# A change to a kernel

A Trainium2 kernel in raw Bass. Each change is traced through the code before it is run; then its result is given, and at the end why.

## The inputs

The reference program's inputs, by name, type and shape:

~~~text
x: float32 [2, 1024, 256]
ctx_1024: float32 [2, 77, 256]
mask_Bx1xS2_if1: int32 [2, 1, 77]
L0_attn_w_attn: float32 [256, 768]
L0_attn_b_attn: float32 [768]
L0_attn_w_proj: float32 [256, 256]
L0_attn_b_proj: float32 [256]
L0_xattn_Wq: float32 [256, 256]
L0_xattn_bq: float32 [256]
L0_xattn_Wk: float32 [256, 256]
L0_xattn_bk: float32 [256]
L0_xattn_Wv: float32 [256, 256]
L0_xattn_bv: float32 [256]
L0_xattn_Wo: float32 [256, 256]
L0_xattn_bo: float32 [256]
L0_ffn_centroids: float32 [8, 256]
L0_ffn_ln_g: float32 [8, 256]
L0_ffn_ln_b: float32 [8, 256]
L0_ffn_w1: float32 [8, 1024, 256]
L0_ffn_b1: float32 [8, 1024]
L0_ffn_w2: float32 [8, 256, 1024]
L0_ffn_b2: float32 [8, 256]
L1_attn_W_qkv: float32 [256, 3072]
L1_attn_b_qkv: float32 [3072]
L1_attn_W_out: float32 [1024, 256]
L1_attn_b_out: float32 [256]
L1_xattn_w_q: float32 [256, 256]
L1_xattn_b_q: float32 [256]
L1_xattn_w_k: float32 [256, 256]
L1_xattn_b_k: float32 [256]
L1_xattn_w_v: float32 [256, 256]
L1_xattn_b_v: float32 [256]
L1_xattn_w_o: float32 [256, 256]
L1_xattn_b_o: float32 [256]
L1_ffn_ln1_w: float32 [256]
L1_ffn_ln2_w: float32 [256]
L1_ffn_wq: float32 [256, 256]
L1_ffn_wk: float32 [256, 256]
L1_ffn_wv: float32 [256, 256]
L1_ffn_wo: float32 [256, 256]
L1_ffn_gate_w: float32 [8, 256]
L1_ffn_w1: float32 [8, 512, 256]
L1_ffn_w2: float32 [8, 256, 512]
L1_ffn_w3: float32 [8, 512, 256]
~~~

## The kernel

This version passes the check below. Parts that the changes do not touch are left out, as marked.

~~~python
import numpy as np
import concourse.bass as bass
from concourse import mybir
from contextlib import ExitStack
F32 = mybir.dt.float32
BF16 = mybir.dt.bfloat16
I32 = mybir.dt.int32
ALU = mybir.AluOpType
ACT = mybir.ActivationFunctionType
AX = mybir.AxisListType
B, S, D = 2, 1024, 256
T = B * S
P = 128
NT = T // P
KD = D // P
C = 256
NC = T // C
CT = C // P
SC = 77
HEADS = 16
E = 8
R = 256
# ... lines 23 to 52 left out
def wait(eng, sem, value):
    if not isinstance(value, int) or value > 0:
        eng.wait_ge(sem, value)
def zero_products(pe, G, bank, n):
    for _ in range(n):
        pe.matmul(bank, G["zerosb"][:, 0:P], G["zerosb"][:], start=True, stop=True)
class ResidualBias:
    def __init__(self, st, G, bias):
        self.X, self.bias = G["X"], bias
        self.rows, self.loaded = st.sb("bias", [P, 1, D]), st.sem("bias_loaded")
    def load(self, pool):
        pool.dma_start(self.rows[:, 0, :], self.bias.partition_broadcast(P)).then_inc(self.loaded, 16)
    def add(self, pool):
# ... lines 66 to 68 left out
class Stage:
# ... lines 70 to 78 left out
    def sb(self, name, shape, dt=F32):
        return self.ctx.enter_context(self.nc.sbuf_tensor(f"{self.name}_{name}", shape, dt))
    def ps(self, name, shape, dt=F32):
        return self.ctx.enter_context(self.nc.psum_tensor(f"{self.name}_{name}", shape, dt))
    def sem(self, name):
        self.sems.append(self.nc.alloc_semaphore(name=f"{self.name}_{name}"))
        return self.sems[-1]
    def block(self):
        return self.nc.Block()
class TokenWeights:
    def __init__(self, nc, G, tag, *, wo=None, wf=None, bf=None, fscale=None, wv=None, bv=None, gate=None, ln2=None,
                 rope=False):
        self.nc, self.G, self.tag, self.given = nc, G, tag, dict(wo=wo, wf=wf, bf=bf, fscale=fscale, wv=wv, bv=bv,
                                                                 gate=gate, ln2=ln2)
# ... lines 93 to 96 left out
    def __enter__(self):
        self.home = Stage(self.nc, self.tag + "w")
        sb, given = self.home.sb, self.given
# ... lines 100 to 104 left out
        def rows(name):
            w = given[name]
            return tile(name, [P, w.shape[0] // P, w.shape[1]], lambda t: t[:], w.rearrange("(k p) n -> p k n", p=P))
        def per_part(name):
# ... lines 109 to 125 left out
    def load(self, eng):
        for dst, src in self.loads:
            eng.dma_start(dst, src).then_inc(self.loaded, 16)
class ContextWeights:
# ... lines 130 to 133 left out
        sb, (ctxT, mask, layers) = self.home.sb, self.given
# ... lines 135 to 147 left out
    def load(self, eng):
        for dst, src in self.loads:
            eng.dma_start(dst, src).then_inc(self.loaded, 16)
def setup_stage(nc, G, x, context, weights):
    with Stage(nc, "init") as st:
        filled, shaped, done = st.sem("filled"), st.sem("shaped"), st.sem("done")
        mS = st.sb("maskS", [P, P])
        mT = st.sb("maskT", [P, P])
        counted = st.sem("counted")
# ... lines 157 to 163 stand in the diff
            def _(sp):
                context.load(sp)
                sp.dma_start(G["X"][:], x.rearrange("(t p) d -> p t d", p=P)).then_inc(G["x_loaded"], 16)
                weights.load(sp)
            @block.gpsimd
            def _(pool):
# ... lines 170 to 175 left out
                def select(t, view, pattern, base, mult, op, fill):
                    pool.affine_select(out=view, in_=view, compare_op=op, fill=fill, base=base,
                                       pattern=pattern, channel_multiplier=mult).then_inc(shaped, 1)
                select(None, G["ident"][:], [[-1, P]], 0, 1, ALU.not_equal, 1.0)
                select(None, mS[:], [[-1, P]], 0, 1, ALU.is_ge, NEG)
                select(None, mT[:], [[1, P]], 0, -1, ALU.is_ge, NEG)
                select(None, G["sel16"][:].rearrange("p (a r) -> p a r", r=32), [[-32, 4], [0, 32]], -16, 1,
# ... lines 183 to 189 stand in the diff
                dve.tensor_copy(G["identb"][:], G["ident"][:])
                dve.tensor_copy(G["maskS"][:], mS[:])
# ... lines 192 to 195 left out
                dve.memset(G["zerosb"][:], 0.0)
                for n, name in enumerate(whole_numbers):
# ... lines 198 to 204 stand in the diff
    v_parts = max(1, v_cols // 512)
    n_rows_units = CT * v_parts if v_cols else (CT if "gate" in has else 0)
# ... lines 207 to 214 left out
    with Stage(nc, tag) as st:
# ... lines 216 to 219 left out
        w_ld, n_loads = weights.loaded, weights.n
# ... lines 221 to 243 left out
        if HPG:
            vst = [st.sb(f"v{p}", [P, HPG // heads_group, CT, heads_group, hd + 1]) for p in range(2)]
        psY = [st.ps(f"psY{p}", [P, CT, D]) for p in range(2)]
        psX = [st.ps(f"psX{p}", [P, CT, KD, P]) for p in range(2)]
# ... lines 248 to 253 stand in the diff
        pu_ready, act_free, dve_free = st.sem("proj_ready"), st.sem("proj_free_act"), st.sem("proj_free_dve")
        keep_y = norm in ("ln_ln", "ln_rms")
# ... lines 256 to 261 left out
            z = xn if norm == "rms" else [st.sb(f"z{p}", [P, CT, D]) for p in range(2)]
# ... lines 263 to 301 left out
        def store_last(eng, which):
            if which == 0 and v_cols:
                eng.wait_ge(dve_free, NC * sum(dve_frees))
# ... lines 305 to 310 left out
        def all_stored(eng, last):
            for p in range(2):
                if NS:
                    eng.wait_ge(f_out[p], (NC // 2 - (last and p == LAST % 2)) * max(1, NS) * store_per_use)
                if v_cols:
                    eng.wait_ge(v_out[p], (NC // 2 - (last and p == LAST % 2)) * 16)
        with st.block() as block:
            @block.sync
            def _(sp):
                def step(front, back):
                    if front and attn is not None:
                        c, p, r = front
                        wait(sp, y_ready, c - 1)
                        sp.dma_start(ot[p][:], attn[:, c * C:(c + 1) * C].rearrange("(k p) t -> p k t", p=P)
                                     ).then_inc(o_ld[p], 16)
                    if not back:
                        for dst, src, sem in later_loads:
                            sp.dma_start(dst, src).then_inc(sem, 16)
# ... lines 329 to 335 stand in the diff
                    c, p, r = chunk(LAST)
                    sp.wait_ge(xn_ready if norm == "rms" else z_ready, NC)
                    sp.dma_start(rows_out[c * C:(c + 1) * C, :].rearrange("(t p) d -> p t d", p=P), z[p][:]
# ... lines 339 to 344 left out
            def _(pool):
                if rows_out is not None:
                    def step(front, back):
# ... lines 348 to 350 left out
                        pool.wait_ge(xn_ready if norm == "rms" else z_ready, c + 1)
# ... lines 352 to 354 left out
                    for p in range(2):
                        pool.wait_ge(z_out[p], (NC // 2 - p) * 16)
                    return
                if wide is not None:
# ... lines 359 to 368 left out
                    for b in range(2):
                        pool.wait_ge(fb_out[b], NC * NS // 2 * 16)
# ... lines 371 to 379 left out
            def _(pe):
# ... lines 381 to 387 left out
                def step(first, front, back):
                    if first and attn is not None:
                        c, p, r = first
                        if c == 0:
                            pe.wait_ge(w_ld, n_loads)
                        pe.wait_ge(o_ld[p], 16 * (r + 1))
                        wait(pe, y_free, c - 1)
                        for t in range(CT):
                            for k in range(kf):
                                mm = pe.matmul(psY[p][:, t, :], ot[p][:, k, t * P:(t + 1) * P], wo[:, k, :],
                                               start=(k == 0), stop=(k == kf - 1))
                        mm.then_inc(y_ready, 1)
                    if back:
                        c, p, r = back
                        if c == 0:
                            pe.wait_ge(w_ld, n_loads)
# ... lines 404 to 412 left out
                        for n, job in enumerate(jobs[:NU]):
# ... lines 414 to 416 left out
                            for k in range(KD):
                                if job[0] == "f":
                                    m = job[1]
                                    mm = pe.matmul(psP[slot][:, 0:C], wfs[:, k, m * P:(m + 1) * P], xT[p][:, k, :],
                                                   start=(k == 0), stop=(k == KD - 1))
                                elif v_cols:
                                    w = min(512, v_cols)
                                    _, t, v = job
                                    mm = pe.matmul(psP[slot][:, 0:w], xT[p][:, k, t * P:(t + 1) * P],
                                                   wvs[:, k, v * w:(v + 1) * w], start=(k == 0), stop=(k == KD - 1))
                                else:
                                    t = job[1]
                                    mm = pe.matmul(psP[slot][:, 0:E], xT[p][:, k, t * P:(t + 1) * P], wg[:, k, :],
# ... lines 430 to 441 left out
            def _(act):
# ... lines 443 to 451 left out
                def projections(middle):
# ... lines 453 to 455 left out
                    for s in range(NS):
# ... lines 457 to 473 left out
                        for i, u in enumerate(us):
# ... lines 475 to 478 left out
                            ins = act.activation(fo[b][:, i, :], psP[slot][:, 0:C], form, bias=bias)
                            if wide is None:
                                ins = act.activation(parts[b][:, i, 0, :], psP[slot][:, 0:C], form, bias=bias)
                            ins.then_inc(act_free, 1)
# ... lines 483 to 525 left out
            def _(dve):
# ... lines 527 to 529 left out
                if ln2s is not None:
                    dve.wait_ge(w_ld, n_loads)
                if x_loaded is not None:
                    dve.wait_ge(x_loaded, 16)
                dve.drain()
                def moments(src, rms):
                    for t in range(CT):
                        dve.bn_stats(stats[:, t, :], src(t))
                    dve.drain()
                    for t in range(CT):
                        ins = dve.bn_aggr(mv[:, t, :], stats[:, t, :])
                    if rms:
                        dve.drain()
                        dve.tensor_tensor(ms[:, :, 0:1], mv[:, :, 0:1], mv[:, :, 0:1], ALU.mult)
                        dve.drain()
                        ins = dve.tensor_tensor(ms[:, :, 1:2], ms[:, :, 0:1], mv[:, :, 1:2], ALU.add)
                    ins.then_inc(var_ready, 1)
                def inverse_root(c, q):
                    dve.wait_ge(sd_ready, c * passes + q + 1)
                    dve.reciprocal(rs[:], sd[:])
                    dve.drain()
                def row_of(c, t):
                    return resid[:, bass.ds(c * CT + t, 1), :].rearrange("p t d -> p (t d)")
                def first_moments(front):
                    c, p, r = front
                    if attn is not None:
                        rows = resid[:, bass.ds(c * CT, CT), :]
# ... lines 557 to 562 stand in the diff
                    inverse_root(c, 0)
                    wait(dve, turned, c - 1)
                    if norm == "rms":
# ... lines 566 to 568 left out
                    for t in range(CT):
                        if norm == "rms":
                            ins = dve.tensor_scalar(xn[p][:, t, :], row_of(c, t), rs[:, t, :], None, ALU.mult)
                        else:
                            ins = dve.tensor_scalar(xn[p][:, t, :], row_of(c, t), mv[:, t, 0:1], rs[:, t, :],
                                                    ALU.subtract, ALU.mult)
                    if norm == "ln":
                        ins.then_inc(xn_ready, 1)
                    elif norm == "rms":
                        dve.drain()
                        dve.tensor_tensor(xn[p][:], xn[p][:], ln2s[:].unsqueeze(1).broadcast_to([P, CT, D]), ALU.mult).then_inc(xn_ready, 1)
                    else:
                        ins.then_inc(kept_ready if norm == "ln_rms" else xn_ready, 1)
                        dve.drain()
                        moments(lambda t: xn[p][:, t, :], norm == "ln_rms")
                def normalise_again(front):
                    c, p, r = front
                    inverse_root(c, 1)
                    if norm == "ln_ln":
                        wait(dve, z_out[p], r * 16)
                        for t in range(CT):
                            ins = dve.tensor_scalar(z[p][:, t, :], xn[p][:, t, :],
                                                    mv[:, t, 0:1], rs[:, t, :], ALU.subtract, ALU.mult)
                        ins.then_inc(z_ready, 1)
                    else:
                        dve.wait_ge(y_kept, c + 1)
                        for t in range(CT):
                            ins = dve.tensor_scalar(xn[p][:, t, :], xn[p][:, t, :], rs[:, t, :], None, ALU.mult)
                        ins.then_inc(xn_ready, 1)
                def rotate(back):
                    c, p, r = back
                    if c == 0:
                        dve.wait_ge(w_ld, n_loads)
# ... lines 602 to 605 left out
                    dve.drain()
                    wait(dve, first_cast, c - 1)
                    dve.tensor_tensor(fo[p][:], straight[p][:], swapped[p][:], ALU.add).then_inc(rotated, 1)
                    dve.drain()
# ... lines 610 to 622 left out
                def values(middle):
                    c, p, r = middle
                    if c == 0:
                        dve.wait_ge(w_ld, n_loads)
# ... lines 627 to 633 left out
                    for t in range(CT):
                        for v in range(v_parts):
# ... lines 636 to 638 left out
                            if v_cols:
# ... lines 640 to 643 left out
                                if bvs is not None:
                                    dve.tensor_tensor(out, src, bvs[:, v * w:(v + 1) * w].rearrange(
                                        "p (g h r) -> p g h r", r=hd, h=heads_group), ALU.add).then_inc(dve_free, 1)
# ... lines 647 to 686 left out
        ready, stored, done = st.sem("ready"), st.sem("stored"), st.sem("done")
# ... lines 688 to 749 left out
    kt, sem = G["ctx_keys"][layer], G["ctx_loaded"][layer]
    loads = []
    for kind, parts in enumerate((CROSS_MAIN, CROSS_REST)):
# ... lines 753 to 762 left out
def cross_attention_stage(nc, G, tag, *, layer, q, o, masked, n_loads, bias, prefetch):
# ... lines 764 to 768 left out
    ROWS_K = [slice(64 * e, 64 * e + MAX_ROW) for e in range(2)]
    MAIN_K = [slice(64 * e, 64 * e + MAX_ROW + 2) for e in range(2)]
    REST_K = [slice(64 * e, 64 * e + CROSS_MAX) for e in range(2)]
    RING = 3
# ... lines 773 to 807 left out
        stored = [st.sem(f"stored{p}") for p in range(3)]
# ... lines 809 to 817 left out
        def load(eng, g, kind):
            for dst, src in loads_of(g, kind):
                eng.dma_start(dst, src).then_inc((main_ld, rest_ld)[kind][g % 4], 16)
# ... lines 821 to 1006 left out
def narrow_attention_stage(nc, G, tag, *, q, k, v, o, causal=False, bias=None, prefetch):
# ... lines 1008 to 1012 left out
    MAIN = [slice(64 * e, 64 * e + MAX_ROW) for e in range(2)]
    MAIN_MAX = [slice(64 * e, 64 * e + MAX_ROW + 2) for e in range(2)]
    RING = 4
    LAG = 3
    VC = hd + 1
# ... lines 1018 to 1022 left out
    NPER = len(periods)
# ... lines 1024 to 1042 left out
    whole = sum(cost(s) for s in stream(1))
# ... lines 1044 to 1047 left out
    CUT = NPOS
# ... lines 1049 to 1051 left out
        first = stream(g)[len(steps[0]) + 4:] if g == 0 else stream(g)[CUT:]
# ... lines 1053 to 1098 left out
        stored = [st.sem(f"stored{p}") for p in range(3)]
# ... lines 1100 to 1131 left out
                def load(g):
                    if g == 2:
                        sp.wait_ge(ones_set[1], 4)
                    wait(sp, pv_done, (g - 2) * NUG)
                    for which in range(2):
                        load_main(sp, g, which)
                    for which in range(2):
                        load_rest(sp, g, which)
# ... lines 1140 to 1391 left out
def wide_attention_stage(nc, G, tag, *, q, k, qb, kb, v, o, sums, bias, prefetch):
# ... lines 1393 to 1398 left out
    RING = QT
    NADD = 6
    added_at = (1, 1, 2, 3, 4, 4, 5, 6)
    with Stage(nc, tag) as st:
# ... lines 1403 to 1419 left out
        psR = st.ps("rows", [P, 2, 512])
# ... lines 1421 to 1434 left out
        stored = [st.sem(f"stored{w}") for w in range(2)]
        late_bias = ResidualBias(st, G, bias)
        with st.block() as block:
# ... lines 1438 to 1683 left out
            def _(dve):
# ... lines 1685 to 1687 left out
                dve.drain()
                dve.memset(G["tick"][:], 0.0).then_inc(set_up, 1)
                def maximum(piece, w, j):
                    g, p, r = piece
                    dve.wait_ge(s_ready, (2 * g + w) * ROWS + j + 1)
                    dve.tensor_reduce(mxw[:, j % 2, :, j // 2:j // 2 + 1], psR[:], AX.X, ALU.max).then_inc(s_free, 1)
                def join_maxima(piece, w):
                    dve.drain()
                    wait(dve, mt_ready, 2 * piece[0] + w)
                    dve.tensor_tensor(mx[:], mxw[:, 0], mxw[:, 1], ALU.max).then_inc(mx_ready, 1)
                def negate_max(piece, w):
# ... lines 1699 to 1704 left out
                    dve.drain()
                    dve.scalar_tensor_tensor(parts[:, 1, :], psR[0:ROWS, 0, 0:P], -1.0, parts[:, 0, :],
                                             ALU.mult, ALU.subtract).then_inc(mt_done, 1)
                def invert(u):
# ... lines 1709 to 1711 left out
                    dve.drain()
                    dve.reciprocal(inv[:], total[:]).then_inc(inv_done, 1)
                def normalize(u, w, r):
                    dve.wait_ge(rec_in, 16 * 2 * (u + 1))
                    wait(dve, stored[w], r * 16)
                    dve.wait_ge(o_copied, u + 1)
                    dve.tensor_tensor(on[w][:], osb[w][:], rec[:], ALU.mult).then_inc(o_done, 1)
# ... lines 1719 to 1749 left out
                two_halves_peeled(dve, n_groups, step)
def n_pieces(K):
# ... lines 1752 to 1758 stand in the diff
    NF = F // P
# ... lines 1760 to 1766 stand in the diff
        eq, cand, l2 = st.sb("eq", [P, NT, E]), st.sb("cand", [P, NT, E]), st.sb("l2", [P, NT, E])
        first = st.sb("first", [P, NT])
        oh = st.sb("onehot", [P, E, KN], BF16)
        before = st.sb("earlier", [P, 1 + E * KN])
        count_i, count = st.sb("count_i", [P, E], I32), st.sb("count", [P, E])
        base, delta = st.sb("base", [P, 1 + E]), st.sb("delta", [P, E])
        ge, owner, table = st.sb("ge", [P, NJ, E - 1]), st.sb("owner", [P, NJ]), st.sb("table", [1, NJ], I32)
        pos, posr = st.sb("pos", [P, E, KN]), st.sb("posr", [P, KN])
        pos_i, block_i, slot_i = (st.sb(n, [P, KN], I32) for n in ("pos_i", "block_i", "slot_i"))
        in_block = st.sb("in_block", [P, KN, NB], BF16)
        by_tile = st.sb("by_tile", [P, KN, 2, NB], BF16)
# ... lines 1778 to 1783 stand in the diff
        table_ready, blocks_ready = st.sem("table_ready"), st.sem("blocks_ready")
        tiles_ready, slots_ready = st.sem("tiles_ready"), st.sem("slots_ready")
        inverted, indices_ready = st.sem("inverted"), st.sem("indices_ready")
        xg = [st.sb(f"xg{p}", [P, RT, D]) for p in range(2)]
# ... lines 1788 to 1790 left out
        w2s = [st.sb(f"w2_{p}", [P, NF, D]) for p in range(2)]
        if affine:
            gb = [st.sb(f"gb{p}", [P, 2, KD]) for p in range(2)]
            b1s = [st.sb(f"b1_{p}", [P, NF]) for p in range(2)]
            b2s = [st.sb(f"b2_{p}", [P, RT, D]) for p in range(2)]
# ... lines 1796 to 1802 stand in the diff
        ld = [st.sem(f"loaded{p}") for p in range(2)]
        gb_ld = [st.sem(f"scales_loaded{p}") for p in range(2)]
        x_ld = [st.sem(f"rows_loaded{p}") for p in range(2)]
        turned, xT_ready = st.sem("turned"), st.sem("xT_ready")
# ... lines 1807 to 1817 stand in the diff
                def step(front, back):
                    if not front:
# ... lines 1820 to 1826 stand in the diff
                                         ).then_inc(gb_ld[p], 16)
                    pairs = [(w1s[p], w1)] + ([(w3s[p], w3)] if w3 is not None else []) + [(w2s[p], w2)]
                    for dst, src in pairs:
                        sp.dma_start(dst[:], src[bass.ds(e, 1), :, :].rearrange("e (k p) n -> p (e k) n", p=P)
                                     ).then_inc(ld[p], 16)
# ... lines 1832 to 1859 stand in the diff
                    p = j % 2
                    wait(pool, turned, j - 1)
                    for t in range(RT):
                        n = j * RT + t
# ... lines 1864 to 1883 stand in the diff
                flat = oh[:].rearrange("p e s -> p (e s)")
                pe.matmul(psU[0][:, 0:E * KN], G["lowerb"][:], flat, start=True, stop=True)
                pe.matmul(psU[1][:, 0:E * KN], G["onesb"][:], flat, start=True, stop=True).then_inc(counted, 1)
                pe.wait_ge(tiles_ready, 2)
                for s in range(KN):
                    if s % (KN // 2) == 0:
                        pe.wait_ge(slots_ready, s // (KN // 2) + 1)
# ... lines 1891 to 1896 stand in the diff
                    wait(pe, xT_ready, j - 1)
                    for t in range(RT):
                        for k in range(KD):
                            mm = pe.transpose(psX[p][:, t, k, :], xg[p][:, t, k * P:(k + 1) * P], G["ident"][:])
                    mm.then_inc(turned, 1)
                def step(front, back):
                    if back:
# ... lines 1904 to 1906 left out
                        for n in range(UP):
                            if not (isinstance(j, int) and j == 0 and n < 4):
                                pe.wait_ge(u_free, j * UP + n - 3)
                            ws = w1s if w3 is None or n % 2 == 0 else w3s
                            m = n if w3 is None else n // 2
                            for k in range(KD):
# ... lines 1913 to 1919 stand in the diff
                            for m in range(NF):
                                if t == 0 and (m == 0 or m > NF - 4):
# ... lines 1922 to 1928 stand in the diff
            @block.scalar
            def _(act):
                act.wait_ge(exp_in, 1)
# ... lines 1932 to 1937 stand in the diff
                        for m in range(NF if w3 is not None else 0):
                            act.wait_ge(u_ready, j * UP + 2 * m + 1)
                            if m >= 2:
                                act.wait_ge(u_free, j * UP + 2 * (m - 1))
                            act.activation(gate[:, m % 2, :], psU[2 * m % 4][:, 0:R], ACT.Silu).then_inc(gated, 1)
                    if front:
                        j, p, r = front
# ... lines 1945 to 1951 stand in the diff
                                ins = act.activation(dst, psX[p][:, :, k, :], ACT.Identity, scale=gb[p][:, 0, k:k + 1],
                                                     bias=gb[p][:, 1, k:k + 1])
                            else:
                                ins = act.activation(dst, psX[p][:, :, k, :], ACT.Copy)
                        ins.then_inc(xT_ready, 1)
                two_halves_odd(act, NJ, step)
            @block.vector
            def _(dve):
                def op(ins):
                    dve.drain()
                def signal(sem):
                    dve.memset(G["tick"][:], 0.0).then_inc(sem, 1)
# ... lines 1964 to 1979 left out
                dve.drain()
# ... lines 1981 to 1986 left out
                dve.wait_ge(counted, 1)
# ... lines 1988 to 2014 left out
                for half in range(2):
                    some = slice(half * KN // 2, (half + 1) * KN // 2)
                    dve.tensor_tensor(in_slot[:, some, :], G["count"][:].unsqueeze(1).broadcast_to([P, KN // 2, P]),
                                      slot_i[:, some].unsqueeze(2).broadcast_to([P, KN // 2, P]), ALU.is_equal
                                      ).then_inc(slots_ready, 1)
                dve.wait_ge(exp_out, 1)
                op(dve.tensor_scalar(first[:], ex[:], 1.0, None, ALU.add))
# ... lines 2022 to 2027 stand in the diff
                op(dve.scalar_tensor_tensor(spare[:], token[:], 0.0, G["spare"][:, K - 1, 0:NB], ALU.is_equal, ALU.mult))
# ... lines 2029 to 2035 stand in the diff
                    j, p, r = back
                    if w3 is None:
# ... lines 2038 to 2043 left out
                    else:
                        for m in range(NF):
                            dve.wait_ge(gated, j * NF + m + 1)
# ... lines 2047 to 2069 stand in the diff
    K16 = nc.dram_tensor("k16_scratch", (3, B, D, S), BF16, kind="Internal").ap()
    V16 = nc.dram_tensor("v16_scratch", (HEADS // 4, 2 * B, P, 4, 4 * 17), F32, kind="Internal").ap()
    QKW = nc.dram_tensor("qk_wide_scratch", (2048, T), F32, kind="Internal").ap()
    QKB = nc.dram_tensor("qk_wide_bf16_scratch", (2048, T), BF16, kind="Internal").ap()
    VW = nc.dram_tensor("vw_scratch", (HEADS // 2, P, NT, 2 * 65), F32, kind="Internal").ap()
    CK = [nc.dram_tensor(f"ctx_k_scratch{i}", (3, D, B * SC), BF16, kind="Internal").ap() for i in range(2)]
    CM = nc.dram_tensor("mask_scratch", (1, HEADS // 2 * B * SC), BF16, kind="Internal").ap()
    OA = nc.dram_tensor("attn_scratch", (D, T), F32, kind="Internal").ap()
# ... lines 2078 to 2084 stand in the diff
    with Stage(nc, "g") as g:
        for name in ("X", "Y"):
# ... lines 2087 to 2092 stand in the diff
        G["tiles"], G["starts"] = g.sb("tiles", [P, 2 * NT]), g.sb("starts", [P, n_pieces(2)])
        G["spare"], G["zeros"] = g.sb("spare", [P, 2, n_pieces(2) * R // P]), g.sb("zeros", [P, 2 * NT * E])
        G["zerosb"] = g.sb("zerosb", [P, 512], BF16)
# ... lines 2096 to 2100 left out
        G["weights_loaded"] = {tag: g.sem(f"weights_loaded_{tag}") for tag in ("c", "t0", "t1", "t2", "t3", "t4", "t5", "t6")}
# ... lines 2102 to 2104 left out
        with weights("t0", wf=A["wf0"], bf=A["bf0"], wv=A["wv0"], bv=A["bv0"], rope=True) as w:
# ... lines 2106 to 2109 left out
            token_stage(nc, G, "t0", w, x_loaded=G["x_loaded"], norm="ln", resid=G["X"], units=units(Q16, K16), outs=V16,
                        later_loads=ctx[0] + ctx[1])
        with weights("t1", wo=A["wo0"], wf=A["wq1"], bf=A["bq1"]) as w:
            narrow_attention_stage(nc, G, "a0", causal=True, bias=A["bo0"], prefetch=w, **a16)
            token_stage(nc, G, "t1", w, norm="ln", attn=OA, resid=G["X"], units=units(Q16))
# ... lines 2115 to 2125 stand in the diff
                                 sums=SW, bias=A["bo3"], prefetch=w)
            token_stage(nc, G, "t4", w, norm="ln", attn=OW, resid=G["X"], units=units(Q16))
        with weights("t5", wo=A["wo4"], wf=A["wf5"], fscale=A["ln1"], wv=A["wv5"]) as w:
            cross_attention_stage(nc, G, "a4", layer=1, q=Q16, o=OA, masked=False, n_loads=16 * len(ctx[1]), bias=A["bo4"],
                                  prefetch=w)
# ... lines 2131 to 2138 stand in the diff
    per_part = lambda v: c(v.reshape(-1, P).T)
    swap = np.arange(D) ^ 1
# ... lines 2141 to 2183 left out
def kernel(**inputs):
    import concourse.bacc as bacc
    from concourse.bass_utils import run_bass_kernel_spmd
    nc = bacc.Bacc("TRN2", target_bir_lowering=False, num_devices=1)
    arrays, args = {}, {}
# ... lines 2189 to 2195 stand in the diff
~~~

## The check

Each version is built for the chip and then run in the instruction-level simulator with its race detector on. The run must end, and the outputs must be finite and agree with the reference within bounds. A version can fail by a data race, a semaphore race, a deadlock, NaN or inf, wrong values, a read of memory that it has not written, or a refusal by the build. The simulator fills memory that was never written with NaN and refuses most reads of bytes that still belong to an earlier tile.

## Change 1, to the kernel above

~~~diff
--- before.py
+++ after.py
@@ -157,7 +157,7 @@
         NB = [n_pieces(k) * R // P for k in (1, 2)]
         whole_numbers = {"expert": ([[0, NT], [1, E]], -E, 0), "count": ([[1, P]], 0, 0), "part": ([[0, 1]], 0, 1),
                          "tiles": ([[P, 2 * NT]], P, 0), "starts": ([[R, n_pieces(2)]], 0, 0),
-                         "spare": ([[T, 2], [P, NB[1]]], T + P, 1)}
+                         "spare": ([[T, 2], [0, NB[1] // 2], [P, 2]], T + P, 1)}
         ints = {name: st.sb(f"{name}_i", list(G[name].shape), I32) for name in whole_numbers}
         with st.block() as block:
             @block.sync
@@ -183,7 +183,8 @@
                        ALU.not_equal, 1.0)
                 select(None, G["lower"][:], [[1, P]], 0, -1, ALU.is_gt, 0.0)
                 for name, (pattern, first, per_part) in whole_numbers.items():
-                    pool.iota(ints[name][:], pattern=pattern, base=first, channel_multiplier=per_part).then_inc(counted, 1)
+                    whole = ints[name][:].rearrange("p k (n t) -> p k n t", t=2) if name == "spare" else ints[name][:]
+                    pool.iota(whole, pattern=pattern, base=first, channel_multiplier=per_part).then_inc(counted, 1)
             @block.vector
             def _(dve):
                 dve.wait_ge(shaped, 5)
@@ -198,7 +199,8 @@
                     dve.wait_ge(counted, n + 1)
                     dve.tensor_copy(G[name][:], ints[name][:])
 def token_stage(nc, G, tag, weights, *, norm, attn=None, resid=None, units=(), wide=None, heads_group=4, hd=16, outs=None,
-                wide_b=None, x_loaded=None, rows_out=None, later_loads=()):
+                wide_b=None, x_loaded=None, rows_out=None, later_loads=(),
+                sums=None, rows_loaded=None):
     has, kf, v_cols, rope = weights.has, weights.kf, weights.v_cols, weights.rope
     n_units = len(units)
     n_rot = n_units if rope else 0
@@ -248,6 +250,7 @@
         psP = [st.ps(f"psP{p}", [P, 512]) for p in range(RP)]
         o_ld = [st.sem(f"attn_loaded{p}") for p in range(2)]
         last_out, last_parts = st.sem("last_stored"), st.sem("last_parts_ready")
+        x_stored = st.sem("x_stored")
         y_ready, y_free = st.sem("y_ready"), st.sem("y_free")
         var_ready, sd_ready = st.sem("var_ready"), st.sem("sd_ready")
         xn_ready, turned, xT_ready = st.sem("xn_ready"), st.sem("turned"), st.sem("xT_ready")
@@ -329,7 +332,15 @@
                     elif wide is not None:
                         store_sets(sp, back)
                         store_values(sp, back)
+                    elif sums is not None:
+                        c, p, r = back
+                        sp.wait_ge(y_free, c + 1)
+                        for first in (c * C, T)[:1 + (c == 0)]:
+                            sp.dma_start(sums[first:first + C, :].rearrange("(t p) d -> p t d", p=P),
+                                         G["X"][:, c * CT:(c + 1) * CT, :]).then_inc(x_stored, 16)
                 in_halves(step)
+                if sums is not None:
+                    sp.wait_ge(x_stored, 16 * (NC + 1))
                 if wide is not None:
                     all_stored(sp, False)
                 elif rows_out is not None:
@@ -557,6 +568,8 @@
                         dve.wait_ge(y_ready, c + 1)
                         dve.tensor_tensor(rows, psY[p][:], rows, ALU.add).then_inc(y_free, 1)
                         dve.drain()
+                    if rows_loaded is not None:
+                        dve.wait_ge(rows_loaded[c], 16)
                     moments(lambda t: row_of(c, t), norm == "rms")
                 def normalise(front):
                     c, p, r = front
@@ -1752,7 +1765,8 @@
     n = K * T // R + E - 1
     assert n % 2
     return n
-def moe_stage(nc, G, tag, K, rows, results, *, F, w1, w2, w3=None, b1=None, b2=None, g=None, b=None, out=None, prefetch=None):
+def moe_stage(nc, G, tag, K, rows, sums, table_of_weights, *, F, w1, w2, w3=None, b1=None, b2=None, g=None, b=None, reload=None,
+              prefetch=None):
     NJ = n_pieces(K)
     NB = NJ * R // P
     KN = K * NT
@@ -1760,7 +1774,6 @@
     RT = R // P
     UP = NF * (2 if w3 is not None else 1)
     affine = g is not None
-    QUARTER = NT // 4
     with Stage(nc, tag) as st:
         lg = G["logits"]
         top = st.sb("top", [P, K, NT])
@@ -1778,6 +1791,13 @@
         in_slot = st.sb("in_slot", [P, KN, P], BF16)
         token, spare = st.sb("token", [P, NB]), st.sb("spare", [P, NB])
         to, fro = st.sb("to", [P, NB], I32), st.sb("fro", [P, NB], I32)
+        onto, beyond = st.sb("onto", [P, NB], I32), st.sb("beyond", [P, NB], I32)
+        row_of, column_of, weight_at = (st.sb(n, [P, NB], I32) for n in ("row_of", "column_of", "weight_at"))
+        of_slot = [st.sb(f"of_slot{p}", [P, RT]) for p in range(2)]
+        weight_ready, table_stored = st.sem("weight_ready"), st.sem("table_stored")
+        slot_weights_ready = st.sem("slot_weights_ready")
+        w_ld = [st.sem(f"slot_weights_loaded{p}") for p in range(2)]
+        y_added = st.sem("y_added")
         ex, weight = st.sb("ex", [P, NT]), st.sb("weight", [P, K, NT])
         oh_ready, counted = st.sem("oh_ready"), st.sem("counted")
         exp_in, exp_out = st.sem("exp_in"), st.sem("exp_out")
@@ -1796,7 +1816,7 @@
         gate = st.sb("gated", [P, 2, R])
         h = [st.sb(f"h{p}", [P, NF, R]) for p in range(2)]
         yo = [st.sb(f"y{p}", [P, RT, D]) for p in range(2)]
-        got = st.sb("got", [P, K, NT, D])
+        biased = st.sb("biased", [P, RT, D]) if affine else None
         psX = [st.ps(f"psX{p}", [P, RT, KD, P]) for p in range(2)]
         psU = [st.ps(f"psU{i}", [P, 512]) for i in range(4)]
         psD = [st.ps(f"psD{p}", [P, RT, D]) for p in range(2)]
@@ -1807,11 +1827,8 @@
         u_ready, u_free, gated = st.sem("up_ready"), st.sem("up_free"), st.sem("gate_ready")
         d_ready, y_ready = st.sem("down_ready"), st.sem("y_ready")
         stored = [st.sem(f"stored{p}") for p in range(2)]
-        fetched = [st.sem(f"fetched{q}") for q in range(4)]
-        ready, sent = st.sem("ready"), st.sem("sent")
         n_ld = 16 * (3 + RT if affine else 3)
         uses = [(NJ + 1) // 2, NJ // 2]
-        X = G["X"]
         with st.block() as block:
             @block.sync
             def _(sp):
@@ -1820,7 +1837,7 @@
                         return
                     j, p, r = front
                     e = sp.value_load(table[0:1, bass.ds(j, 1)], min_val=0, max_val=E - 1)
-                    wait(sp, d_ready, j - 1)
+                    wait(sp, d_ready, RT * (j - 1))
                     if affine:
                         for i, src in enumerate((g, b)):
                             sp.dma_start(gb[p][:, i, :], src[bass.ds(e, 1), :, :].rearrange("e p k -> p (e k)")
@@ -1832,28 +1849,20 @@
                     if affine:
                         sp.dma_start(b1s[p][:], b1[bass.ds(e, 1), :, :].rearrange("e p k -> p (e k)")
                                      ).then_inc(ld[p], 16)
-                        wait(sp, y_ready, j - 1)
+                        wait(sp, y_ready, RT * (j - 1))
                         for t in range(RT):
                             sp.dma_start(b2s[p][:, t, :], b2[bass.ds(e, 1), :].broadcast_to([P, D])
                                          ).then_inc(ld[p], 16)
-                if prefetch:
-                    prefetch.load(sp)
+                    if prefetch and isinstance(j, int) and j == 2:
+                        prefetch.load(sp)
                 sp.wait_ge(table_ready, 1)
                 two_halves_odd(sp, NJ, step)
                 for p in range(2):
                     sp.wait_ge(stored[p], 16 * RT * uses[p])
-                for q in range(4):
-                    for k in range(K):
-                        at = (k * NT + q * QUARTER) * P
-                        sp.dma_start(got[:, k, q * QUARTER:(q + 1) * QUARTER, :],
-                                     results[at:at + QUARTER * P, :].rearrange("(t p) d -> p t d", p=P)
-                                     ).then_inc(fetched[q], 16)
-                if out is not None:
-                    for t in range(0, NT, 2):
-                        sp.wait_ge(ready, t + 2)
-                        sp.dma_start(out[t * P:(t + 2) * P, :].rearrange("(t p) d -> p t d", p=P), X[:, t:t + 2, :]
-                                     ).then_inc(sent, 16)
-                    sp.wait_ge(sent, 16 * NT // 2)
+                if reload is not None:
+                    for c in range(NC):
+                        sp.dma_start(G["X"][:, c * CT:(c + 1) * CT, :],
+                                     sums[c * C:(c + 1) * C, :].rearrange("(t p) d -> p t d", p=P)).then_inc(reload[c], 16)
             @block.gpsimd
             def _(pool):
                 def gather(j):
@@ -1864,20 +1873,38 @@
                         pool.indirect_dma_start(xg[p][:, t, :], None, rows,
                                                 bass.IndirectOffsetOnAxis(ap=fro[:, n:n + 1], axis=0)
                                                 ).then_inc(x_ld[p], 16)
+                def gather_weights(j):
+                    p = j % 2
+                    for t in range(RT):
+                        n = j * RT + t
+                        pool.indirect_dma_start(of_slot[p][:, t:t + 1], None, table_of_weights,
+                                                bass.IndirectOffsetOnAxis(ap=weight_at[:, n:n + 1], axis=0)
+                                                ).then_inc(w_ld[p], 16)
                 def scatter(j):
                     p = j % 2
-                    pool.wait_ge(y_ready, j + 1)
+                    if j:
+                        pool.wait_ge(stored[1 - p], 16 * RT * ((j - 1) // 2 + 1))
+                    else:
+                        pool.wait_ge(y_added, 16)
                     for t in range(RT):
+                        pool.wait_ge(y_ready, RT * j + t + 1)
                         n = j * RT + t
-                        pool.indirect_dma_start(results, bass.IndirectOffsetOnAxis(ap=to[:, n:n + 1], axis=0),
-                                                yo[p][:, t, :], None).then_inc(stored[p], 16)
+                        pool.indirect_dma_start(sums, bass.IndirectOffsetOnAxis(ap=onto[:, n:n + 1], axis=0),
+                                                yo[p][:, t, :], None, compute_op=ALU.add).then_inc(stored[p], 16)
+                pool.dma_start(sums[0:T, :].rearrange("(t p) d -> p t d", p=P), G["Y"][:], accum_op=ALU.add).then_inc(y_added, 16)
                 pool.wait_ge(indices_ready, 1)
                 gather(0)
                 gather(1)
+                pool.wait_ge(slot_weights_ready, 1)
+                pool.wait_ge(table_stored, 16)
+                gather_weights(0)
+                gather_weights(1)
                 for j in range(NJ):
                     if j + 2 < NJ:
                         gather(j + 2)
                     scatter(j)
+                    if j + 2 < NJ:
+                        gather_weights(j + 2)
             @block.tensor
             def _(pe):
                 pe.wait_ge(oh_ready, 1)
@@ -1891,6 +1918,7 @@
                     mm = pe.matmul(psU[2][:, 0:2 * NB], in_slot[:, s, :], by_tile[:, s].rearrange("p a n -> p (a n)"),
                                    start=s == 0, stop=s == KN - 1)
                 mm.then_inc(inverted, 1)
+                zero_products(pe, G, psU[3][:], 20)
                 def turn(front):
                     j, p, r = front
                     pe.wait_ge(x_ld[p], 16 * RT * (r + 1))
@@ -1913,7 +1941,7 @@
                                 mm = pe.matmul(psU[n % 4][:, 0:R], ws[p][:, k, m * P:(m + 1) * P], xT[p][:, k, :],
                                                start=(k == 0), stop=(k == KD - 1))
                             mm.then_inc(u_ready, 1)
-                        wait(pe, y_ready, j - 1)
+                        wait(pe, y_ready, RT * (j - 1))
                         for t in range(RT):
                             if t == 1 and front:
                                 turn(front)
@@ -1922,7 +1950,7 @@
                                     pe.wait_ge(u_free, j * UP + max(m + 1, NF - 3) * (UP // NF))
                                 mm = pe.matmul(psD[p][:, t, :], h[p][:, m, t * P:(t + 1) * P], w2s[p][:, m, :],
                                                start=(m == 0), stop=(m == NF - 1))
-                        mm.then_inc(d_ready, 1)
+                            mm.then_inc(d_ready, 1)
                     else:
                         turn(front)
                 two_halves_odd(pe, NJ, step)
@@ -1932,6 +1960,9 @@
                 act.activation(ex[:], first[:], ACT.Exp).then_inc(exp_out, 1)
                 act.wait_ge(blocks_ready, 1)
                 act.activation(by_tile[:, :, 1, :], in_block[:], ACT.Copy, scale=G["part"][:, 0:1]).then_inc(tiles_ready, 1)
+                act.wait_ge(weight_ready, 1)
+                act.dma_start(table_of_weights[0:P * KN, :].rearrange("(p s) a -> p (s a)", p=P),
+                              weight[:].rearrange("p k t -> p (k t)")).then_inc(table_stored, 16)
                 def step(front, back):
                     if back:
                         j, p, r = back
@@ -1945,7 +1976,7 @@
                         if affine:
                             act.wait_ge(gb_ld[p], 32 * (r + 1))
                         act.wait_ge(turned, j + 1)
-                        wait(act, d_ready, j - 1)
+                        wait(act, d_ready, RT * (j - 1))
                         for k in range(KD):
                             dst = xT[p][:, k, :].rearrange("p (t q) -> p t q", q=P)
                             if affine:
@@ -2022,6 +2053,7 @@
                 op(dve.reciprocal(weight[:, 0, :], first[:]))
                 if K == 2:
                     op(dve.tensor_tensor(weight[:, 1, :], ex[:], weight[:, 0, :], ALU.mult))
+                signal(weight_ready)
                 dve.wait_ge(inverted, 1)
                 op(dve.tensor_copy(spare[:], psU[2][:, NB:2 * NB]))
                 op(dve.tensor_tensor(token[:], psU[2][:, 0:NB], spare[:], ALU.add))
@@ -2029,7 +2061,13 @@
                 op(dve.scalar_tensor_tensor(to[:], token[:], -float(P), spare[:], ALU.add, ALU.add))
                 op(dve.tensor_scalar(fro[:], to[:], T - 1, None, ALU.bitwise_and))
                 signal(indices_ready)
-                op(dve.tensor_tensor(X[:], X[:], G["Y"][:], ALU.add))
+                dve.tensor_scalar(row_of[:], to[:], P - 1, KN.bit_length() - 1, ALU.bitwise_and, ALU.logical_shift_left)
+                dve.tensor_scalar(column_of[:], to[:], P.bit_length() - 1, KN - 1, ALU.logical_shift_right, ALU.bitwise_and)
+                dve.tensor_scalar(beyond[:], to[:], K * T, K - 1, ALU.bitwise_and, ALU.logical_shift_right)
+                dve.drain()
+                dve.tensor_tensor(weight_at[:], row_of[:], column_of[:], ALU.add)
+                op(dve.tensor_tensor(onto[:], fro[:], beyond[:], ALU.add))
+                signal(slot_weights_ready)
                 def step(front, back):
                     if not back:
                         return
@@ -2047,23 +2085,17 @@
                             dve.wait_ge(u_ready, j * UP + 2 * m + 2)
                             dve.tensor_tensor(h[p][:, m, :], psU[(2 * m + 1) % 4][:, 0:R], gate[:, m % 2, :],
                                               ALU.mult).then_inc(u_free, 2)
-                    dve.wait_ge(d_ready, j + 1)
                     wait(dve, stored[p], 16 * RT * r)
-                    if affine:
-                        dve.tensor_tensor(yo[p][:], psD[p][:], b2s[p][:], ALU.add).then_inc(y_ready, 1)
-                    else:
-                        dve.tensor_copy(yo[p][:], psD[p][:]).then_inc(y_ready, 1)
+                    dve.wait_ge(w_ld[p], 16 * RT * (r + 1))
+                    for t in range(RT):
+                        dve.wait_ge(d_ready, RT * j + t + 1)
+                        rows_of_t = psD[p][:, t, :]
+                        if affine:
+                            dve.tensor_tensor(biased[:, t, :], psD[p][:, t, :], b2s[p][:, t, :], ALU.add)
+                            dve.drain()
+                            rows_of_t = biased[:, t, :]
+                        dve.tensor_scalar(yo[p][:, t, :], rows_of_t, of_slot[p][:, t:t + 1], None, ALU.mult).then_inc(y_ready, 1)
                 two_halves_odd(dve, NJ, step)
-                dve.drain()
-                for q in range(4):
-                    dve.wait_ge(fetched[q], 16 * K)
-                    for k in range(K):
-                        for t in range(q * QUARTER, (q + 1) * QUARTER):
-                            ins = dve.scalar_tensor_tensor(X[:, t, :], got[:, k, t, :], weight[:, k, t:t + 1],
-                                                           X[:, t, :], ALU.mult, ALU.add)
-                            if k == K - 1:
-                                ins.then_inc(ready, 1)
-                        dve.drain()
 def decoder(nc, A, out):
     G = {"cos": A["cos"], "sin": A["sin"]}
     Q16 = nc.dram_tensor("q16_scratch", (3, B, D, S), BF16, kind="Internal").ap()
@@ -2078,7 +2110,8 @@
     SW = nc.dram_tensor("sums_wide_scratch", (2, 2, 4, 512), F32, kind="Internal").ap()
     OW = nc.dram_tensor("attn_wide_scratch", (1024, T), F32, kind="Internal").ap()
     ZD = nc.dram_tensor("rows_scratch", (T, D), F32, kind="Internal").ap()
-    RE = nc.dram_tensor("results_scratch", (2 * T + n_pieces(2) * R, D), F32, kind="Internal").ap()
+    SE = nc.dram_tensor("sums_scratch", (T + R, D), F32, kind="Internal").ap()
+    WT = nc.dram_tensor("slot_weights_scratch", (2 * T, 1), F32, kind="Internal").ap()
     def units(*scratches):
         return [scr[:, :, m * P:(m + 1) * P, :] for scr in scratches for m in range(KD)]
     a16 = dict(q=Q16, k=K16, v=V16, o=OA)
@@ -2087,6 +2120,7 @@
             G[name] = g.sb(name, [P, NT, D])
         G["ident"], G["lower"], G["ones"], G["sel16"] = (g.sb(n, [P, P]) for n in ("ident", "lower", "ones", "sel16"))
         G["x_loaded"] = g.sem("x_loaded")
+        rows_loaded = [g.sem(f"rows_loaded{c}") for c in range(NC)]
         G["identb"], G["maskS"], G["maskT"] = (g.sb(n, [P, P], BF16) for n in ("identb", "maskSb", "maskTb"))
         G["lowerb"], G["onesb"] = g.sb("lowerb", [P, P], BF16), g.sb("onesb", [P, P], BF16)
         G["expert"], G["count"], G["part"] = g.sb("expert", [P, NT, E]), g.sb("count", [P, P]), g.sb("part", [P, 1])
@@ -2115,11 +2149,11 @@
         with weights("t2", wo=A["wo1"], gate=A["cent"]) as w:
             cross_attention_stage(nc, G, "a1", layer=0, q=Q16, o=OA, masked=True, n_loads=16 * len(ctx[0]), bias=A["bo1"],
                                   prefetch=w)
-            token_stage(nc, G, "t2", w, norm="ln_ln", attn=OA, resid=G["X"], rows_out=ZD)
+            token_stage(nc, G, "t2", w, norm="ln_ln", attn=OA, resid=G["X"], rows_out=ZD, sums=SE)
         with weights("t3", wf=A["wf3"], bf=A["bf3"], wv=A["wv3"], bv=A["bv3"]) as w:
-            moe_stage(nc, G, "e2", 1, ZD, RE, F=1024, w1=A["w1_2"], w2=A["w2_2"], b1=A["b1_2"], b2=A["b2_2"],
-                      g=A["g_2"], b=A["b_2"], prefetch=w)
-            token_stage(nc, G, "t3", w, norm="ln", resid=G["X"], units=[None] * 16, wide=QKW, wide_b=QKB, outs=VW,
+            moe_stage(nc, G, "e2", 1, ZD, SE, WT, F=1024, w1=A["w1_2"], w2=A["w2_2"], b1=A["b1_2"], b2=A["b2_2"],
+                      g=A["g_2"], b=A["b_2"], reload=rows_loaded, prefetch=w)
+            token_stage(nc, G, "t3", w, rows_loaded=rows_loaded, norm="ln", resid=G["X"], units=[None] * 16, wide=QKW, wide_b=QKB, outs=VW,
                         heads_group=2, hd=64)
         with weights("t4", wo=A["wo3"], wf=A["wq4"], bf=A["bq4"]) as w:
             wide_attention_stage(nc, G, "a3", q=QKW[0:1024], k=QKW[1024:2048], qb=QKB[0:1024], kb=QKB[1024:2048], v=VW, o=OW,
@@ -2131,8 +2165,8 @@
             token_stage(nc, G, "t5", w, norm="ln_rms", attn=OA, resid=G["X"], units=units(Q16, K16), outs=V16)
         with weights("t6", wo=A["wo5"], ln2=A["ln2"], gate=A["gate"]) as w:
             narrow_attention_stage(nc, G, "a5", prefetch=w, **a16)
-            token_stage(nc, G, "t6", w, norm="rms", attn=OA, resid=G["Y"], rows_out=ZD)
-        moe_stage(nc, G, "e6", 2, ZD, RE, F=512, w1=A["w1_6"], w3=A["w3_6"], w2=A["w2_6"], out=out)
+            token_stage(nc, G, "t6", w, norm="rms", attn=OA, resid=G["Y"], rows_out=ZD, sums=out)
+        moe_stage(nc, G, "e6", 2, ZD, out, WT, F=512, w1=A["w1_6"], w3=A["w3_6"], w2=A["w2_6"])
 def layout(inputs):
     a = {k: np.asarray(v) for k, v in inputs.items()}
     c = np.ascontiguousarray
@@ -2189,7 +2223,7 @@
     for name, a in layout(inputs).items():
         arrays[f"in_{name}"] = a
         args[name] = nc.dram_tensor(f"in_{name}", a.shape, mybir.dt.from_np(a.dtype), kind="ExternalInput").ap()
-    out = nc.dram_tensor("out", (T, D), F32, kind="ExternalOutput").ap()
+    out = nc.dram_tensor("out", (T + R, D), F32, kind="ExternalOutput").ap()
     decoder(nc, args, out)
     r = run_bass_kernel_spmd(nc, [arrays], core_ids=[0])
-    return r.results[0]["out"].reshape(B, S, D)
+    return r.results[0]["out"][0:T].reshape(B, S, D)
~~~

### Trace

1. The hunks in order:
- Init: the `spare` iota pattern is now 3-D, through a view.
- `token_stage`: adds `sums`, `rows_loaded` and semaphore `x_stored`; SP stores X chunks to `sums`; DVE waits for `rows_loaded[c]`.
- `moe_stage` setup: drops `got`, `fetched`, `ready`, `sent`; adds `onto`, `beyond`, `row_of`, `column_of`, `weight_at`, `of_slot`, `biased` and six semaphore names.
- SP: waits scaled by RT, prefetch moved to `j == 2`, results load replaced by `reload`.
- Pool: `gather_weights`, accumulating scatter, accumulate of Y.
- PE: 20 zero products into `psU[3]`; `d_ready` increments per t.
- ACT: stores the weight table; a scaled wait.
- DVE: new index arithmetic, a per-t scaled output, final combine removed.
- Decoder: `SE`, `WT`, `rows_loaded`, and `out` of T + R rows.

2. Spare indices. NJ is 15 for K=1 and 23 for K=2; NB is 30 and 46. With n = 2a + t the new spare is K*T + P + 128t + p. An empty slot has token 0, so `to` = K*T + 128t + p. Then `fro` = 128t + p, and `beyond` = (K*T) >> (K-1) = 2048 for both K. `onto` = 2048 + 128t + p, which lies in [T, T+256). Can a full slot reach those rows? Its `to` is below K*T, so `beyond` is 0. The table has T + R = 2304 rows, so every index is in bounds.

3. Weight indices. `row_of` = (to & 127) << 4 for KN=16, or << 5 for KN=32. `column_of` = (to >> 7) & (KN-1), which is k*NT + t. The table is stored as `"(p s) a -> p (s a)"` from `weight` flattened as (k t), so the two layouts agree. A spare slot takes column t, whose weight exists. The three independent ops are followed by `dve.drain()`, then the two adds, with a drain inside the second `op` before `signal(slot_weights_ready)`. The values are small, so fp32 arithmetic is exact.

4. Initial contents of `sums`. For c=0 the tuple slice gives rows 0 and T; otherwise it gives one. That is NC + 1 = 9 DMAs, and `sp.wait_ge(x_stored, 16 * (NC + 1))` waits for 144, the whole total. Each read of X follows `sp.wait_ge(y_free, c + 1)`, raised by the DVE add. In t6 the residual is Y and X is not written, so X + Y is still the intended base. The spare rows T to T+255 are initialised too, so the accumulating scatter reads no NaN there.

5. Could accumulates into `sums` overlap? Y's accumulate is completed by `pool.wait_ge(y_added, 16)` before scatter 0. Scatter 1 waits `stored[0]` >= 32, scatter 2 waits `stored[1]` >= 32, and scatter 14 waits `stored[1]` >= 32*7 = 224, the full count of tiles 1, 3, ..., 13. Within a tile the two DMAs are both in flight, but one piece belongs to one expert, so its tokens are distinct, and spare rows differ by 128t + p. No row is shared.

6. `of_slot[p]`. `gather_weights(j + 2)` stands after `scatter(j)`, which waited `y_ready` >= 2j + 2; both DVE reads of that buffer have completed. DVE waits `w_ld[p]` at 32(r+1) before the next reads. The table is guarded by `pool.wait_ge(table_stored, 16)`. ACT issues the store after `weight_ready`, which DVE signals before its `inverted` wait, so no cycle appears.

7. Removed waits and reload. The `fetched` waits left with the reads they guarded. SP reloads X after both `stored` totals: for K=1, uses are 8 and 7, giving 256 and 224. t3's DVE waits `rows_loaded[c]` >= 16 before `moments`. Its list index needs an integer c; the helper `in_stages` is left out, as is `two_halves_odd`, which decides whether an integer j equal to 2 occurs. Neither can be judged from the print.

8. Scaled waits. The old `j - 1` meant tiles 0 to j-2 complete; `RT * (j - 1)` means the same: j=2 gives 2, j=14 gives 26. The uses on SP, PE and ACT are consistent. `h[p]` is rewritten only after DVE has passed the last `d_ready` count of tile j-2.

9. Zero products: `psU[3]` is a separate bank, 512 fp32 wide, and later PE writes follow on the same queue. `zerosb` is set in init. Space falls: `got` was 16 KiB or 32 KiB per partition, against 2 KiB for `biased` and small index tiles.

10. `psD` under the per-t signal. The shape `[P, RT, D]` is 2 * 256 * 4 = 2048 bytes per partition, exactly one bank, so t=0 is bytes 0 to 1023 and t=1 is bytes 1024 to 2047 of the same bank, all four quadrants. Previously one increment followed t=1 and DVE waited `d_ready` >= j + 1. Now `mm.then_inc(d_ready, 1)` stands inside the t loop.

11. Trip j=0: PE finishes t=0 and `d_ready` becomes 1. DVE, once `w_ld[0]` holds 32, passes `dve.wait_ge(d_ready, RT * j + t + 1)` with value 1 and reads `psD[0][:, 0, :]`. PE goes through `turn(front)` if there is a front, then writes `psD[0][:, 1, :]`. Does anything make that write wait for the read? `wait(pe, y_ready, RT * (j - 1))` stands before the t loop and only covers tile j-2. The `x_ld` and `u_free` waits do not depend on this tile's output read. At j=7 DVE passes at 15 while PE may write t=1 of `psD[1]`; the last trip, j=14 with no front, has not even the transposes between.

12. Do disjoint columns close it? The Trainium skill's PSUM page says a TensorE write and a VectorE access to one bank and quadrant at once collide even at disjoint columns, and that guards must go by bank and quadrant. The t=1 group's `start=True` clears only bits, so t=0 data stays; the fault is the unordered access. Both the affine `tensor_tensor` of e2 and the `tensor_scalar` of e6 read PSUM this way.

13. Weighing: indices, initial sums, accumulates and reload close on their waits. The helpers are unseen. The one fault that the printed lines show is the bank shared by DVE's t=0 read and PE's t=1 write, met first in e2. The forecast is a PSUM bank conflict reported as a race; the remaining doubt is whether the detector compares banks or only bytes.

Verdict before the run: it fails with a data race (chance of passing: 27 in 100).

### Result

The version failed with a data race.

~~~text
PsumBankConflict: PSUM bank conflict (core 0): DVE READ(e2_psD0) and the earlier PE WRITE(e2_psD0) both use PSUM bank 6, partitions 0-31, and nothing orders them: the earlier instruction is PE instruction #3857 and engine DVE is only synchronized with PE instructions through #3845.
Prior Instruction I-9635 :  PE Matmult out=[dt.float32@e2_psD0_set+256:[[512, 128], [1, 256]]] in=[dt.float32@e2_w2_0_set+1792:[[2048, 128], [1, 256]], dt.float32@e2_h0_set+1920:[[2048, 128], [1, 128]]] start_tensor_calc=False stop_tensor_calc=True tile_size=(128, 128) tile_position=(0, 0)  update:S[e2_down_ready]++1
Current Instruction I-10083 : DVE TensorTensor wait:S[e2_down_ready]>=1 out=[dt.float32@e2_biased_set:[[512, 128], [1, 256]]] in=[dt.float32@e2_psD0_set:[[512, 128], [1, 256]], dt.float32@e2_b2_0_set:[[512, 128], [1, 256]]] op=AluOpType.add 
~~~

## Trying a fix

Steps 10 to 12 found this: PE #3857 writes e2_psD0 at +256, the t=1 half of bank 6, while the DVE read waits only for `e2_down_ready` >= 1. DVE can wait for the whole tile; psX, psU and psD already fill all eight banks.

~~~diff
--- before.py
+++ after.py
@@ -2088,6 +2088,6 @@
                     wait(dve, stored[p], 16 * RT * r)
                     dve.wait_ge(w_ld[p], 16 * RT * (r + 1))
+                    dve.wait_ge(d_ready, RT * j + RT)
                     for t in range(RT):
-                        dve.wait_ge(d_ready, RT * j + t + 1)
                         rows_of_t = psD[p][:, t, :]
                         if affine:
~~~

The hoisted wait counts both increments of tile j, so no PE write to that bank is open when DVE reads; the `y_ready` wait already covers its reuse. PE never needs tile j's output to finish t=1, so no cycle appears. Hidden risks remain: the in-flight accumulating scatters of one tile, and whether the left-out helper gives SP an integer j of 2 for the prefetch. A pass is likelier than not. Chance of passing: 77 in 100.

The patched version passed the check.

The run confirms that one wait per tile for both `d_ready` increments is enough for the check; the patched version was not run on a chip. It is a cure, for e2 and e6 alike, since both use these lines. It gives up the overlap of DVE's t=0 output with PE's t=1 matmuls; the `d_ready` increment per t now serves no wait of its own, while `y_ready` per t still lets scatters start separately.

## Why change 1 failed

The deciding rule is on the Trainium skill's PSUM page: two engines in one bank and quadrant need ordering, even at disjoint columns. Before the change, the single `d_ready` increment after the last t, with DVE's wait for `j + 1`, supplied that order. By the page a chip is at risk too: an overlap raises `PSUM_COLLISION` and the reader mostly gets wrong data.

The trace in hindsight. The verdict before the run was right, and for the real cause: steps 10 to 12 decided it, and the reported pair is step 11's trip j=0.

Step 13's doubt, "whether the detector compares banks or only bytes", is settled: it compares banks. Step 7 left the unprinted `in_stages` and `two_halves_odd` open; the patched version leaves the list index and the `j == 2` test as they were and passes, so neither stops it in the check.

To carry over. When one completion signal for a PSUM tile is split into one per part, check whether the parts share a bank and quadrant, and whether the consumer's read of the first part is ordered with the TensorE write of the next.
